# A change to a kernel

A Trainium2 kernel in raw Bass. Each change is traced through the code before it is run; then its result is given, and at the end why.

## The inputs

From the reference program:

~~~python
kernel_name = 'mk_macaron_d4_jaxref_r8_e13a2c'
~~~

The reference program's inputs, by name, type and shape:

~~~text
L0_attn_X: float32 [4, 512, 128]
L0_attn_Wq: float32 [128, 1024]
L0_attn_Wk: float32 [128, 1024]
L0_attn_Wv: float32 [128, 1024]
L0_attn_Wpost: float32 [1024, 128]
L0_ffn_gate_w: float32 [8, 128]
L0_ffn_w1: float32 [8, 128, 512]
L0_ffn_b1: float32 [8, 512]
L0_ffn_w2: float32 [8, 512, 128]
L0_ffn_b2: float32 [8, 128]
L1_attn_ln_g: float32 [128]
L1_attn_ln_b: float32 [128]
L1_attn_w_qkv: float32 [128, 384]
L1_attn_b_qkv: float32 [384]
L1_attn_w_rel: float32 [8, 16]
L1_attn_w_out: float32 [128, 128]
L1_attn_b_out: float32 [128]
L1_ffn_wqkv: float32 [2, 128, 1536]
L1_ffn_q_scale: float32 [2, 64]
L1_ffn_k_scale: float32 [2, 64]
L1_ffn_wo: float32 [2, 512, 128]
L1_ffn_ln_g: float32 [2, 128]
L1_ffn_ln_b: float32 [2, 128]
L1_ffn_w1: float32 [2, 128, 682]
L1_ffn_b1: float32 [2, 682]
L1_ffn_w2: float32 [2, 341, 128]
L1_ffn_b2: float32 [2, 128]
L2_attn_log_dt: float32 [128]
L2_attn_log_A_real: float32 [128, 32]
L2_attn_A_imag: float32 [128, 32]
L2_attn_C_real: float32 [128, 32]
L2_attn_C_imag: float32 [128, 32]
L2_attn_W: float32 [128, 128]
L2_attn_b: float32 [128]
L2_ffn_W_in: float32 [128, 128]
L2_ffn_in_norm_w: float32 [128]
L2_ffn_Wr: float32 [8, 128]
L2_ffn_expert_bias: float32 [8]
L2_ffn_Wg: float32 [8, 512, 128]
L2_ffn_Wu: float32 [8, 512, 128]
L2_ffn_Wd: float32 [8, 128, 512]
L2_ffn_enorm_w: float32 [8, 128]
L2_ffn_out_norm_w: float32 [128]
L2_ffn_W_out: float32 [128, 128]
L3_attn_WQ: float32 [16, 8, 128]
L3_attn_WK: float32 [16, 8, 128]
L3_attn_WV: float32 [16, 8, 128]
L3_attn_WO: float32 [16, 128, 8]
L3_ffn_gate_w: float32 [32, 128]
L3_ffn_w_gate_up: float32 [32, 128, 128]
L3_ffn_w_down: float32 [32, 64, 128]
L3_ffn_shared_w_gate_up: float32 [128, 128]
L3_ffn_shared_w_down: float32 [64, 128]
~~~

## The kernel

This version passes the check below. Parts that the changes do not touch are left out, as marked.

~~~python
import math
import numpy as np
import concourse.bass as bass
from concourse import mybir
from contextlib import ExitStack
F32 = mybir.dt.float32
ALU = mybir.AluOpType
ACT = mybir.ActivationFunctionType
X_AXIS = mybir.AxisListType.X
P = 128
BATCH, SEQ, DIM = 4, 512, 128
TOKENS = BATCH * SEQ
TILES = TOKENS // P
GROUPS = 4
GROUP = TOKENS // GROUPS
TPG = TILES // GROUPS
# ... lines 17 to 23 stand in the diff
        "lf_out_projected", "lf_scores", "lf_down", "lf_turned", "probs_turned", "scores"],
    "vector": [
        "moe0_hidden", "heads_done", "lf_rotated", "lf_out", "lf_added", "lf_probs_copied_dve",
        "lf_hidden", "lf_ffn_added", "s4_kernel", "att_added", "maxima", "probs_copied"],
    "scalar": [
        "probs", "lf_squared", "lf_keys", "lf_probs", "lf_probs_copied_act", "lf_out_copied"],
}
class Arena:
    def __init__(self, tensor, floats):
        self.tensor, self.floats, self.at = tensor, floats, 0
    def reset(self, at=0):
        self.at = at
    def take(self, *shape, parts=P):
        n = int(np.prod(shape))
        assert self.at + n <= self.floats, (self.at, n)
        view = self.tensor[0:parts, self.at:self.at + n]
        self.at += n
        if len(shape) == 2:
            view = view.rearrange("p (a b) -> p a b", a=shape[0])
        elif len(shape) == 3:
            view = view.rearrange("p (a b c) -> p a b c", a=shape[0], b=shape[1])
        elif len(shape) == 4:
            view = view.rearrange("p (a b c d) -> p a b c d", a=shape[0], b=shape[1], c=shape[2])
        return view
class Program:
    def __init__(self, nc, ctx, ins, out, scratch):
        self.nc, self.ins, self.out, self.scratch = nc, ins, out, scratch
        self.ctx = ctx
        self.x = ctx.enter_context(nc.sbuf_tensor("x", [P, TILES, DIM], F32))
        self.xn = ctx.enter_context(nc.sbuf_tensor("xn", [P, TILES, DIM], F32))
        self.xT = ctx.enter_context(nc.sbuf_tensor("xT", [P, TOKENS], F32))
        self.ident = ctx.enter_context(nc.sbuf_tensor("ident", [P, P], F32))
        self.stats = ctx.enter_context(nc.sbuf_tensor("stats", [P, TILES, 6], F32))
        self.moments = ctx.enter_context(nc.sbuf_tensor("moments", [P, TILES, 2], F32))
        self.ln_a = ctx.enter_context(nc.sbuf_tensor("ln_a", [P, TILES], F32))
        self.spare = ctx.enter_context(nc.sbuf_tensor("spare", [P, 1], F32))
        self.ln_b = ctx.enter_context(nc.sbuf_tensor("ln_b", [P, TILES], F32))
        floats = 45600
        self.arena = Arena(ctx.enter_context(nc.sbuf_tensor("arena", [P, floats], F32)), floats)
        self.ps = ctx.enter_context(nc.psum_tensor("ps", [P, 8, 512], F32))
        self.sems, self.blocks = {}, 0
    def sem(self, name):
        if name not in self.sems:
            self.sems[name] = self.ctx.enter_context(self.nc.semaphore(name))
        return self.sems[name]
def bc(ap, n):
    return ap.unsqueeze(2).broadcast_to([ap.shape[0], ap.shape[1], n])
def hold(k, eng, name, value):
    eng.wait_ge(k.sem(name), value)
    eng.sem_inc(k.sem("holds"), 1)
def use_table(k, a, function):
    a.activation(k.spare[:, :], k.ident[:, 0:1], function)
def norm_dve(k, v, n, src, dst, eps=LN_EPS, center=True):
    v.drain()
    for t in range(TILES):
        v.bn_stats(k.stats[:, t, :], src[:, t, :])
    v.drain()
    for t in range(TILES):
        v.bn_aggr(k.moments[:, t, :], k.stats[:, t, :])
    v.drain()
    mean, var = k.moments[:, :, 0], k.moments[:, :, 1]
    if not center:
        v.tensor_tensor(k.ln_a[:, :], mean, mean, ALU.mult)
        v.drain()
        v.tensor_tensor(k.moments[:, :, 1], k.ln_a[:, :], var, ALU.add)
        v.drain()
    v.tensor_scalar(k.ln_a[:, :], var, eps, None, ALU.add).then_inc(k.sem("ln_var"), 1)
    v.wait_ge(k.sem("ln_sd"), n + 1)
    v.reciprocal(k.ln_b[:, :], k.ln_b[:, :])
    v.drain()
    for t in range(TILES):
        if center:
            o = v.tensor_scalar(dst[:, t, :], src[:, t, :], k.moments[:, t, 0:1], k.ln_b[:, t:t + 1],
                                ALU.subtract, ALU.mult)
        else:
            o = v.tensor_scalar(dst[:, t, :], src[:, t, :], k.ln_b[:, t:t + 1], None, ALU.mult)
# ... lines 100 to 104 left out
def transpose_pe(k, pe, src, ln=None):
    for g in range(GROUPS):
        if ln is not None:
            pe.wait_ge(k.sem("ln_done"), ln * GROUPS + g + 1)
        for j in range(TPG):
            t = pe.transpose(k.ps[:, g, j * P:(j + 1) * P], src[:, g * TPG + j, :], k.ident[:, :])
        t.then_inc(k.sem("ln_transposed"), 1)
def transpose_act(k, a, n, dst, gain=None, shift=None):
    for g in range(GROUPS):
# ... lines 114 to 117 left out
        else:
            a.activation(to, k.ps[:, g, :], ACT.Identity, bias=shift, scale=gain).then_inc(k.sem("xT_ready"), 1)
# ... lines 120 to 123 left out
def add_back_pe(k, pe, n, yT):
    for g in range(GROUPS):
        pe.wait_ge(k.sem("y_evacuated"), n * GROUPS + g + 1)
        for j in range(TPG):
            t = pe.transpose(k.ps[:, 4 + g, j * P:(j + 1) * P],
                             yT[:, g * GROUP + j * P:g * GROUP + (j + 1) * P], k.ident[:, :])
# ... lines 130 to 142 left out
def first_of_largest(k, v, cur, best, mask, rank, top):
    experts = cur.shape[2]
    v.drain()
    v.tensor_reduce(best, cur, X_AXIS, ALU.max)
# ... lines 147 to 151 left out
    v.tensor_reduce(top, mask, X_AXIS, ALU.max)
# ... lines 153 to 155 left out
def gates_out_pe(k, pe, n, gates, chunks):
    pe.wait_ge(k.sem("gates_ready"), n + 1)
    flat = gates.rearrange("p e t -> p (e t)")
    for c in range(chunks):
        t = pe.transpose(k.ps[:, 5, c * P:(c + 1) * P], flat[:, c * P:(c + 1) * P], k.ident[:, :])
# ... lines 161 to 229 left out
                g, c = divmod(step, C0)
                if step >= 4:
                    pe.wait_ge(k.sem("moe0_relu"), at + step - 3)
                pe.matmul(k.ps[:, 4 + step % 4, :], w[:, c * P:(c + 1) * P],
                          k.xT[:, g * GROUP:(g + 1) * GROUP], start=True, stop=True)\
                    .then_inc(k.sem("moe0_up"), 1)
            for step in range(3):
                up(step)
            for step in range(STEPS0):
                if step + 3 < STEPS0:
                    up(step + 3)
                g, c = divmod(step, C0)
                pe.wait_ge(k.sem("moe0_hidden"), at + (step + 1 + LEAD))
                pe.matmul(k.ps[:, g, :], w[:, F0 + c * P:F0 + (c + 1) * P], b["hid"][:, step % 4, :],
                          start=False, stop=True, skip_group_check=True).then_inc(k.sem("moe0_down"), 1)
    add_back_pe(k, pe, k.back_calls[m], b["yT"])
def relu_moe_act(k, a, m, n, ln):
    b = relu_moe_layout(k)
    norm_act(k, a, ln)
    transpose_act(k, a, k.xt_calls[m], k.xT)
    a.wait_ge(k.sem("gate_shifted"), n + 1)
    a.activation(b["logits"], b["logits"], ACT.Exp).then_inc(k.sem("gate_exp"), 1)
    gates_out_act(k, a, k.gate_stores[m], b["rows"], 1, None, None)
    base = n * E0 * STEPS0
    with a.Fori(0, E0 // 2) as i:
        for s in range(2):
            at = base + i * (2 * STEPS0) + s * STEPS0
            a.wait_ge(k.sem("moe0_hidden"), at + LEAD)
            for step in range(STEPS0):
                c = step % C0
                a.wait_ge(k.sem("moe0_up"), at + step + 1)
                if step >= 4:
                    a.wait_ge(k.sem("moe0_hidden"), at + (step - 3 + LEAD))
                a.activation(b["relu"][:, step % 4, :], k.ps[:, 4 + step % 4, :], ACT.Relu,
                             bias=b["w"][:, s, 2 * F0 + c:2 * F0 + c + 1]).then_inc(k.sem("moe0_relu"), 1)
    a.wait_ge(k.sem("moe0_down"), LEAD + base + E0 * STEPS0)
    add_back_act(k, a, k.back_calls[m], b["yT"], 0.5)
def relu_moe_dve(k, v, m, n, ln):
    b = relu_moe_layout(k)
    norm_dve(k, v, ln, k.x[:, :, :], k.xn[:, :, :])
    gc = k.gate_calls[m]
    v.wait_ge(k.sem("gate_logits"), gc + 1)
    v.tensor_copy(b["logits"], k.ps[:, 4, 0:TILES * E0].rearrange("p (t e) -> p t e", t=TILES))
    first_of_largest(k, v, b["logits"], b["best"], b["mask"], b["rank"], b["top"])
    v.tensor_tensor(b["logits"], b["logits"], bc(b["best"], E0), ALU.subtract).then_inc(k.sem("gate_shifted"), 1)
    v.wait_ge(k.sem("gate_exp"), n + 1)
    v.tensor_reduce(b["sum"], b["logits"], X_AXIS, ALU.add)
    v.drain()
    v.reciprocal(b["sum"], b["sum"])
    v.drain()
    v.tensor_tensor(b["gates"].rearrange("p e t -> p t e"), b["mask"], bc(b["sum"], E0), ALU.mult)\
        .then_inc(k.sem("gates_ready"), 1)
    base = n * E0 * STEPS0
    wbase = 16 * E0 * n
    with v.Fori(0, E0 // 2) as i:
        for s in range(2):
            at = base + i * (2 * STEPS0) + s * STEPS0
            v.wait_ge(k.sem(f"moe0_w{s}"), wbase + 32 * i + 32)
            v.wait_ge(k.sem("moe0_down"), at + LEAD)
            for step in range(STEPS0):
                g = step // C0
                v.wait_ge(k.sem("moe0_relu"), at + step + 1)
                if step >= 4:
                    v.wait_ge(k.sem("moe0_down"), at + (step - 3 + LEAD))
                v.tensor_tensor(b["hid"][:, step % 4, :], b["relu"][:, step % 4, :],
                                b["gb"][:, s, g * GROUP:(g + 1) * GROUP], ALU.mult)\
                    .then_inc(k.sem("moe0_hidden"), 1)
    add_back_dve(k, v, k.back_calls[m])
HD0, HD1 = 64, 8
# ... lines 299 to 304 stand in the diff
        self.name, self.blocks, self.width, self.causal, self.bias = name, blocks, width, causal, bias
        self.heads = P // width
        self.hold = min(self.heads, 4)
        self.steps = self.hold * KTILES
        self.rounds = self.heads // self.hold
A0 = Attention("a0", 8, HD0)
A1 = Attention("a1", 1, HD1, bias=True)
A3 = Attention("a3", 1, HD1, causal=True)
def attention_layout(k, c):
    a = k.arena
    a.reset()
    b = {}
    b["w"] = a.take(3 * P)
    b["mask"] = a.take(c.heads)
# ... lines 319 to 332 stand in the diff
        b["w_rel"] = a.take(HEADS)[0:HD1, :]
        b["rel_pe"] = a.take(2 * SEQ)[0:HD1, :]
        b["rel"] = a.take(2 * SEQ)[0:HEADS, :]
    if c.blocks > 1:
        b["gelu"] = a.take(2, c.blocks * P)
        b["gT"] = a.take(2, c.blocks * P)
    else:
        b["attT"] = a.take(TOKENS)
    return b
def attention_sync(k, sp, m, n, ln, c):
    b = attention_layout(k, c)
    w = k.ins[c.name + "_w"]
    sp.wait_ge(k.sem("x_updated"), m + 1)
    ready = k.sem(c.name + "_loaded")
    sp.dma_start(b["mask"], k.ins[c.name + "_mask"]).then_inc(ready, 16)
    sp.dma_start(b["w_out"], k.ins[c.name + "_w_out"]).then_inc(ready, 16)
    sp.dma_start(b["tri"], k.ins["tri"]).then_inc(ready, 16)
    weights = k.sem("att_w")
    wb = k.att_blocks[m]
    def load(i):
        sp.dma_start(b["w"], w[bass.ds(i, 1), :, :].rearrange("a p c -> (a p) c")).then_inc(weights, 16)
    load(0)
    if c.blocks > 1:
        with sp.Fori(0, c.blocks - 1) as i:
            sp.wait_ge(k.sem("v_projected"), (wb + 1) * GROUPS + i * GROUPS)
            load(i + 1)
    if c.bias:
        sp.dma_start(b["vec"], k.ins["a1_vec"]).then_inc(ready, 16)
        sp.dma_start(b["v_bias"], k.ins["a1_v_bias"].partition_broadcast(P)).then_inc(ready, 16)
        sp.dma_start(b["out_bias"], k.ins["a1_out_bias"].partition_broadcast(P)).then_inc(ready, 16)
        sp.dma_start(b["w_rel"], k.ins["a1_w_rel"]).then_inc(k.sem("rel_loaded"), 16)
        sp.dma_start(b["rel_pe"], k.ins["rel_pe"]).then_inc(k.sem("rel_loaded"), 16)
        sp.wait_ge(k.sem("rel_ready"), 1)
        sp.dma_start(k.rel_dram, b["rel"]).then_inc(k.sem("rel_stored"), 16)
        sp.wait_ge(k.sem("rel_stored"), 16)
        shifted = bass.AP(tensor=k.rel_dram.tensor, offset=k.rel_dram.offset + P - 1,
                          ap=[[2 * SEQ, HEADS], [-1, P], [1, SPAN]])
        sp.dma_start(k.toeplitz_dram, shifted).then_inc(k.sem("toeplitz_stored"), 16)
        sp.wait_ge(k.sem("toeplitz_stored"), 16)
        with sp.Fori(0, BATCH) as bt:
            with sp.Fori(0, c.rounds) as r:
                for s in range(c.hold):
                    sp.wait_ge(k.sem("toeplitz_used"), bt * c.heads + r * c.hold + (s + 1))
                    src = k.toeplitz_dram[bass.ds(r * c.hold + s, 1), :, :].rearrange("h p m -> (h p) m")
                    sp.dma_start(b["toeplitz"][:, s, :], src).then_inc(k.sem(f"toeplitz{s}"), 16)
def attention_loops(eng, c, head0, block_of_heads, begin, iteration):
    if c.blocks > 1:
        with eng.Fori(0, c.blocks) as blk:
            head = head0 + blk * (BATCH * c.heads)
            block_of_heads(blk)
            begin(head, 0)
            with eng.Fori(0, BATCH - 1) as bt:
                iteration(head0 + blk * (BATCH * c.heads) + bt * c.heads, bt, 0, False)
            iteration(head + (BATCH - 1) * c.heads, BATCH - 1, 0, True)
    else:
        block_of_heads(0)
        with eng.Fori(0, BATCH) as bt:
            head = head0 + bt * c.heads
            begin(head, bt)
            with eng.Fori(0, c.rounds - 1) as r:
                iteration(head0 + bt * c.heads + r * c.hold, bt, r, False)
            iteration(head + (c.rounds - 1) * c.hold, bt, c.rounds - 1, True)
def attention_pe(k, pe, m, n, ln, c):
    b = attention_layout(k, c)
    head0, wb = k.att_calls[m] * HEAD_RUNS, k.att_blocks[m]
    transpose_pe(k, pe, k.xn, ln + (1 if c.bias else 0))
    pe.wait_ge(k.sem("xT_ready"), (k.xt_calls[m] + 1) * GROUPS)
    if c.bias:
        pe.wait_ge(k.sem("rel_loaded"), 32)
        for h in range(2):
            r = pe.matmul(k.ps[0:HEADS, 6 + h, :], b["w_rel"], b["rel_pe"][:, h * SEQ:(h + 1) * SEQ],
                          start=True, stop=True)
        r.then_inc(k.sem("rel_multiplied"), 1)
        pe.wait_ge(k.sem("rel_ready"), 1)
    pe.wait_ge(k.sem(c.name + "_loaded"), 16 * (6 if c.bias else 3))
    def block_of_heads(blk):
        pe.wait_ge(k.sem("att_w"), 16 * (wb + 1) + 16 * blk)
        pe.wait_ge(k.sem("heads_done"), LEAD + head0 + blk * (BATCH * c.heads))
        for g in range(GROUPS):
            xg = k.xT[:, g * GROUP:(g + 1) * GROUP]
            pe.matmul(k.ps[:, g, :], b["w"][:, 0:P], xg, start=True, stop=True).then_inc(k.sem("qk_projected"), 1)
            pe.matmul(k.ps[:, 4 + g, :], b["w"][:, P:2 * P], xg, start=True, stop=True)\
                .then_inc(k.sem("qk_projected"), 1)
        for g in range(GROUPS):
            pe.wait_ge(k.sem("qk_ready"), 8 * wb + 2 * g + 1 + 8 * blk)
            for j in range(TPG):
                t = g * TPG + j
                o = pe.matmul(k.ps[:, g, j * P:(j + 1) * P], k.xT[:, t * P:(t + 1) * P], b["w"][:, 2 * P:3 * P],
                              start=True, stop=True)
            o.then_inc(k.sem("v_projected"), 1)
        pe.wait_ge(k.sem("qk_ready"), 8 * (wb + 1) + 8 * blk)
        hold(k, pe, "v_ready", GROUPS * (wb + 1) + GROUPS * blk)
    def scores(head, bt, step):
        s, j = divmod(step % c.steps, KTILES)
        at = head * KTILES
# ... lines 428 to 441 stand in the diff
        at = head * KTILES
        def turn(step):
            tiles = step % KTILES + 1 if c.causal else KTILES
            pe.wait_ge(k.sem("probs"), at + (step + 1 + LEAD))
# ... lines 446 to 452 stand in the diff
            tiles = j + 1 if c.causal else KTILES
            pe.wait_ge(k.sem("probs_copied"), at + (step + 1 + LEAD))
            if j == 0:
                pe.wait_ge(k.sem("heads_done"), head + (s - 1 + LEAD))
            for t in range(tiles):
                o = pe.matmul(k.ps[:, 4 + s % 2, j * c.width:(j + 1) * c.width],
                              b["pT"][:, step % 2, t * P:(t + 1) * P],
                              b["v"].rearrange("p t d -> p (t d)")
                              [:, bass.ds(bt * SEQ + r * (c.hold * c.width) + (t * P + s * c.width), c.width)],
                              start=(t == 0), stop=(t == tiles - 1))
# ... lines 463 to 478 stand in the diff
        with pe.Fori(0, TILES // 2) as i:
            for s in range(2):
                pe.wait_ge(k.sem("att_gelu"), i * 2 + (s + 1))
                for h in range(2):
                    for j in range(4):
                        cc = 4 * h + j
                        o = pe.transpose(k.ps[:, 2 * s + h, j * P:(j + 1) * P],
                                         b["gelu"][:, s, cc * P:(cc + 1) * P], k.ident[:, :])
                    o.then_inc(k.sem("gelu_turned"), 1)
            for s in range(2):
                pe.wait_ge(k.sem("gelu_copied"), i * 4 + (2 * s + 2))
                pe.wait_ge(k.sem("att_added"), LEAD + i * 2)
                for cc in range(c.blocks):
                    o = pe.matmul(k.ps[:, 4 + s, 0:P], b["gT"][:, s, cc * P:(cc + 1) * P], b["w_out"][:, cc, :],
                                  start=(cc == 0), stop=(cc == c.blocks - 1))
                o.then_inc(k.sem("att_projected"), 1)
    else:
        for g in range(GROUPS):
            for j in range(TPG):
                t = g * TPG + j
                o = pe.transpose(k.ps[:, g, j * P:(j + 1) * P], b["att"][:, t, :], k.ident[:, :])
            o.then_inc(k.sem("att_turned"), 1)
        for g in range(GROUPS):
            pe.wait_ge(k.sem("att_copied"), (n + k.flat_calls[m]) * GROUPS + g + 1)
            for j in range(TPG):
                t = g * TPG + j
                o = pe.matmul(k.ps[:, 4 + g, j * P:(j + 1) * P], b["attT"][:, t * P:(t + 1) * P], b["w_out"][:, 0, :],
                              start=True, stop=True)
            o.then_inc(k.sem("flat_projected"), 1)
def attention_act(k, a, m, n, ln, c):
    b = attention_layout(k, c)
    head0, wb = k.att_calls[m] * HEAD_RUNS, k.att_blocks[m]
    norm_act(k, a, ln)
    if c.bias:
        norm_act(k, a, ln + 1)
        a.wait_ge(k.sem("a1_loaded"), 16 * 6)
        transpose_act(k, a, k.xt_calls[m], k.xT, b["vec"][:, 0:1], b["vec"][:, 1:2])
        a.wait_ge(k.sem("rel_multiplied"), 1)
        a.activation(b["rel"].rearrange("h (a b) -> h a b", a=2), k.ps[0:HEADS, 6:8, :], ACT.Copy)\
            .then_inc(k.sem("rel_ready"), 1)
    else:
        transpose_act(k, a, k.xt_calls[m], k.xT)
    def block_of_heads(blk):
        a.wait_ge(k.sem("heads_done"), LEAD + head0 + blk * (BATCH * c.heads))
        for g in range(GROUPS):
            for half, dst in enumerate((b["q"], b["k"])):
                a.wait_ge(k.sem("qk_projected"), 8 * wb + 2 * g + half + 1 + 8 * blk)
                to, src = dst[:, g * GROUP:(g + 1) * GROUP], k.ps[:, 4 * half + g, :]
                if c.bias:
                    o = a.activation(to, src, ACT.Identity, bias=b["vec"][:, 2 + half:3 + half])
                else:
                    o = a.activation(to, src, ACT.Copy)
                o.then_inc(k.sem("qk_ready"), 1)
    def iteration(head, bt, r, last):
        at = head * KTILES
# ... lines 534 to 542 stand in the diff
    attention_loops(a, c, head0, block_of_heads, lambda head, bt: None, iteration)
    a.wait_ge(k.sem("heads_done"), LEAD + head0 + HEAD_RUNS)
    if c.blocks > 1:
        use_table(k, a, ACT.Gelu)
        with a.Fori(0, TILES // 2) as i:
            for s in range(2):
                a.wait_ge(k.sem("gelu_turned"), LEAD + i * 4)
                a.activation(b["gelu"][:, s, :], b["att"][:, bass.ds(i * 2 + s, 1), :].rearrange("p a c -> p (a c)"),
                             ACT.Gelu).then_inc(k.sem("att_gelu"), 1)
            for s in range(2):
                for h in range(2):
                    a.wait_ge(k.sem("gelu_turned"), i * 4 + (2 * s + h + 1 + LEAD))
                    if s == 0 and h == 0:
                        a.wait_ge(k.sem("att_projected"), LEAD + i * 2)
                    a.activation(b["gT"][:, s, h * 512:(h + 1) * 512], k.ps[:, 2 * s + h, :], ACT.Copy)\
                        .then_inc(k.sem("gelu_copied"), 1)
    else:
        for g in range(GROUPS):
            a.wait_ge(k.sem("att_turned"), (n + k.flat_calls[m]) * GROUPS + g + 1)
            a.activation(b["attT"][:, g * GROUP:(g + 1) * GROUP], k.ps[:, g, :], ACT.Copy)\
                .then_inc(k.sem("att_copied"), 1)
def attention_dve(k, v, m, n, ln, c):
    b = attention_layout(k, c)
    head0, wb = k.att_calls[m] * HEAD_RUNS, k.att_blocks[m]
    norm_dve(k, v, ln, k.x[:, :, :], k.xn[:, :, :])
    if c.bias:
        norm_dve(k, v, ln + 1, k.xn[:, :, :], k.xn[:, :, :])
    v.wait_ge(k.sem(c.name + "_loaded"), 16 * (6 if c.bias else 3))
    def block_of_heads(blk):
        for g in range(GROUPS):
            v.wait_ge(k.sem("v_projected"), GROUPS * wb + g + 1 + GROUPS * blk)
            to, src = b["v"][:, g * TPG:(g + 1) * TPG, :], k.ps[:, g, :].rearrange("p (a b) -> p a b", a=TPG)
            if c.bias:
                o = v.tensor_tensor(to, src, b["v_bias"].unsqueeze(1).broadcast_to([P, TPG, P]), ALU.add)
            else:
                o = v.tensor_copy(to, src)
            o.then_inc(k.sem("v_ready"), 1)
        hold(k, v, "qk_ready", 8 * (wb + 1) + 8 * blk)
    def mask(head, bt, r, s):
        if s >= c.hold:
            v.wait_ge(k.sem("scores"), head * KTILES + ((s - c.hold + 1) * KTILES + LEAD))
        v.tensor_scalar(b["qm"][:, s % c.hold, :], b["q"][:, bass.ds(bt * SEQ, SEQ)],
                        b["mask"][:, bass.ds(r * c.hold + s % c.hold, 1)], None, ALU.mult)\
            .then_inc(k.sem("queries_masked"), 1)
    def maximum(head, step):
        at = head * KTILES
        s, j = divmod(step % c.steps, KTILES)
        cols = (j + 1) * P if c.causal else SEQ
        negmax = b["negmax"][:, step % c.steps:step % c.steps + 1]
        if c.bias:
# ... lines 593 to 601 stand in the diff
                v.drain()
# ... lines 603 to 609 stand in the diff
        at = head * KTILES
        def copy(step):
            cols = (step % KTILES + 1) * P if c.causal else SEQ
            v.wait_ge(k.sem("values"), at + (step - 1 + LEAD))
            v.wait_ge(k.sem("probs_turned"), at + (step + 1 + LEAD))
            v.tensor_copy(b["pT"][:, step % 2, 0:cols], k.ps[:, 2 + step % 2, 0:cols])\
                .then_inc(k.sem("probs_copied"), 1)
        def finish(s):
            total = b["sum"][:, KTILES * s:KTILES * s + KTILES]
            v.wait_ge(k.sem("values"), at + (KTILES * (s + 1) + LEAD))
            v.reciprocal(total, total)
            v.drain()
            col = r * (c.hold * c.width) + s * c.width
            if c.blocks > 1:
                col = blocks_loop["blk"] * P + col
            out = b["att"][:, bass.ds(bt * KTILES, KTILES), bass.ds(col, c.width)]
            v.tensor_tensor(out, k.ps[:, 4 + s % 2, 0:KTILES * c.width].rearrange("p (a b) -> p a b", a=KTILES),
                            bc(total, c.width), ALU.mult).then_inc(k.sem("heads_done"), 1)
        for step in range(c.steps):
            copy(step)
# ... lines 630 to 637 stand in the diff
            mask(head, bt + 1 if c.rounds == 1 else bt, r if c.rounds == 1 else r + 1, 2 * c.hold - 1)
        finish(c.hold - 1)
# ... lines 640 to 647 stand in the diff
    if c.bias:
        v.sem_inc(k.sem("toeplitz_used"), c.hold)
    attention_loops(v, c, head0, first_block, begin, iteration)
    if c.blocks > 1:
        v.tensor_tensor(k.x[:, :, :], k.x[:, :, :], k.xn[:, :, :], ALU.add)
        with v.Fori(0, TILES // 2) as i:
            for s in range(2):
                xt = k.x[:, bass.ds(i * 2 + s, 1), :].rearrange("p a d -> p (a d)")
                v.drain()
                v.wait_ge(k.sem("att_projected"), i * 2 + (s + 1 + LEAD))
                v.tensor_tensor(xt, k.ps[:, 4 + s, 0:P], xt, ALU.add).then_inc(k.sem("att_added"), 1)
        v.drain()
        v.tensor_copy(k.ln_a[:, :], k.x[:, :, 0]).then_inc(k.sem("x_updated"), 1)
    else:
        if c.bias:
            v.tensor_tensor(k.x[:, :, :], k.x[:, :, :], b["out_bias"].unsqueeze(1).broadcast_to([P, TILES, P]), ALU.add)
            v.drain()
        for g in range(GROUPS):
            v.wait_ge(k.sem("flat_projected"), (n + k.flat_calls[m]) * GROUPS + g + 1)
            xg = k.x[:, g * TPG:(g + 1) * TPG, :]
            o = v.tensor_tensor(xg, k.ps[:, 4 + g, :].rearrange("p (a b) -> p a b", a=TPG), xg, ALU.add)
        o.then_inc(k.sem("x_updated"), 1)
def lay_out_attention(a, i):
    import numpy as _np
    c, f = _np.ascontiguousarray, _np.float32
    feature = _np.arange(P)
    for at, n in ((A0, "a0"), (A1, "a1"), (A3, "a3")):
        a[n + "_mask"] = c((feature[:, None] // at.width == _np.arange(at.heads)[None, :]).astype(f)
                           * f(1.0 / math.sqrt(at.width)))
    a["tri"] = _np.where(feature[:, None] >= feature[None, :], f(0), f(-1e30)).astype(f)
    a["a0_w"] = c(_np.stack([i["L0_attn_Wq"], i["L0_attn_Wk"], i["L0_attn_Wv"]]).reshape(3, P, 8, P)
                  .transpose(2, 1, 0, 3).reshape(8, P, 3 * P))
    a["a0_w_out"] = c(i["L0_attn_Wpost"].reshape(8, P, P).transpose(1, 0, 2))
    a["a1_w"] = c(i["L1_attn_w_qkv"][None])
    a["a1_w_out"] = c(i["L1_attn_w_out"].reshape(P, 1, P))
    bq = i["L1_attn_b_qkv"].reshape(3, P)
    a["a1_vec"] = c(_np.stack([i["L1_attn_ln_g"], i["L1_attn_ln_b"], bq[0], bq[1]], axis=1))
    a["a1_v_bias"], a["a1_out_bias"], a["a1_w_rel"] = c(bq[2]), i["L1_attn_b_out"], i["L1_attn_w_rel"]
    a["a3_w"] = c(_np.stack([i["L3_attn_WQ"], i["L3_attn_WK"], i["L3_attn_WV"]]).reshape(3, P, P)
                  .transpose(2, 0, 1).reshape(1, P, 3 * P))
    a["a3_w_out"] = c(i["L3_attn_WO"].transpose(0, 2, 1).reshape(P, 1, P))
    pos = _np.arange(-(SEQ - 1), SEQ, dtype=f)[:, None]
    div = _np.exp(_np.arange(0, HD1, 2, dtype=f) * f(-math.log(10000.0) / HD1)).astype(f)
    angle = (pos * div).astype(_np.float64)
    pe = _np.zeros((2 * SEQ, HD1), f)
    pe[:2 * SEQ - 1, 0::2], pe[:2 * SEQ - 1, 1::2] = _np.sin(angle)[::-1], _np.cos(angle)[::-1]
    a["rel_pe"] = c(pe.T)
E2, F2 = 8, 512
C2 = F2 // P
W2_COLS = 3 * F2
STEPS2 = GROUPS * C2
def swiglu_layout(k):
    a = k.arena
    a.reset()
    b = {}
    b["small"] = a.take(2 * P + E2 + 32 + 2)
    b["w_in"], b["w_out"] = b["small"][:, 0:P], b["small"][:, P:2 * P]
    b["router"] = b["small"][:, 2 * P:2 * P + E2]
    b["gains"] = b["small"][:, 2 * P + E2 + 32:]
    b["rank"] = a.take(32)
    b["e_bias"] = a.take(E2)
    b["h"] = a.take(TILES, P)
    b["hT"] = a.take(TOKENS)
    b["sq"] = a.take(TILES, P)
    for name in ("logits", "cur", "mask1", "mask2", "pick"):
        b[name] = a.take(TILES, E2)
    b["best"], b["top"] = a.take(TILES), a.take(TILES)
    b["l"] = a.take(2, TILES)
    b["g"] = a.take(2, TILES)
    b["gates"] = a.take(E2, TILES)
# ... lines 718 to 749 left out
def project_back_pe(k, pe, b, n, src, w, signal):
    for g in range(GROUPS):
        for j in range(TPG):
            t = g * TPG + j
            o = pe.matmul(k.ps[:, 4 + g, j * P:(j + 1) * P], src[:, t * P:(t + 1) * P], w, start=True, stop=True)
# ... lines 755 to 806 left out
def swiglu_act(k, a, m, n, ln):
# ... lines 808 to 815 left out
    a.activation(b["g"], b["l"], ACT.Exp).then_inc(k.sem("pair_exp"), 1)
# ... lines 817 to 823 left out
        for step in range(STEPS2):
# ... lines 825 to 835 left out
def swiglu_dve(k, v, m, n, ln):
# ... lines 837 to 851 left out
    for r, mask in enumerate(("mask1", "mask2")):
        v.tensor_tensor(b["pick"], b["logits"], b[mask], ALU.mult)
        v.drain()
        v.tensor_reduce(b["l"][:, r, :], b["pick"], X_AXIS, ALU.add)
# ... lines 856 to 873 left out
    def output_norm(ee, e, s):
        v.wait_ge(k.sem("moe2_squared"), ee)
        v.tensor_reduce(b["ms"], b["sq"], X_AXIS, ALU.add)
# ... lines 877 to 928 left out
def small_layout(k):
# ... lines 930 to 936 left out
    for name in ("logits", "cur", "mask", "chosen", "probs"):
# ... lines 938 to 990 left out
        at = (n * UNITS + unit) * GROUPS
# ... lines 992 to 1005 left out
        for step in range(units * GROUPS):
# ... lines 1007 to 1014 left out
def small_act(k, a, m, n, ln):
# ... lines 1016 to 1019 left out
    a.activation(b["probs"], b["probs"], ACT.Exp).then_inc(k.sem("moe3_exp"), 1)
    gates_out_act(k, a, k.gate_stores[m], b["rows"], 4, None, None)
    def body(unit, units, i=None):
        at = (n * UNITS + unit) * GROUPS
        a.wait_ge(k.sem("moe3_multiplied"), at)
        for step in range(units * GROUPS):
# ... lines 1026 to 1034 left out
def small_dve(k, v, m, n, ln):
# ... lines 1036 to 1044 left out
    for r in range(TOP3):
        first_of_largest(k, v, b["cur"], b["best"], b["mask"], b["rank"], b["top"])
        if r == 0:
            v.tensor_tensor(b["probs"], b["logits"], bc(b["best"], E3), ALU.subtract)\
# ... lines 1049 to 1055 left out
    v.tensor_reduce(b["sum"], b["probs"], X_AXIS, ALU.add)
# ... lines 1057 to 1059 left out
    v.tensor_tensor(b["probs"], b["probs"], bc(b["sum"], E3), ALU.mult)
    v.drain()
    v.tensor_tensor(b["probs"], b["probs"], b["chosen"], ALU.mult)
    v.drain()
    v.tensor_reduce(b["sum"], b["probs"], X_AXIS, ALU.add)
# ... lines 1065 to 1067 left out
    v.tensor_tensor(b["probs"], b["probs"], bc(b["sum"], E3), ALU.mult)
# ... lines 1069 to 1071 left out
    v.tensor_tensor(b["gates"].rearrange("p e t -> p t e"), b["probs"], b["mask"], ALU.mult)\
        .then_inc(k.sem("gates_ready"), 1)
    def body(unit, units, i=None):
        at = (n * UNITS + unit) * GROUPS
        v.wait_ge(k.sem("moe3_down"), at)
        for step in range(units * GROUPS):
# ... lines 1078 to 1119 left out
def s4d_layout(k):
# ... lines 1121 to 1126 left out
    b["steps"] = half(RSTEP + QSTEPS)
# ... lines 1128 to 1147 left out
    b["bias"] = a.take(P)
# ... lines 1149 to 1156 left out
def s4d_sync(k, sp, m, n, ln):
# ... lines 1158 to 1162 left out
    sp.dma_start(b["steps"], k.ins["s4_steps"].partition_broadcast(H4)).then_inc(par, 16)
# ... lines 1164 to 1167 left out
    sp.dma_start(b["bias"], k.ins["s4_bias"].partition_broadcast(P)).then_inc(k.sem("s4_weights"), 16)
    sp.wait_ge(k.sem("s4_kernel"), LEAD + P // CHUNK4)
    src = b["k32"].rearrange("r (q a) d -> r q a d", a=4)
    for a_ in range(4):
        sp.dma_start(b["kt"][32 * a_:32 * a_ + 32, :, :], src[:, :, a_, :]).then_inc(k.sem("s4_kernel_moved"), 16)
# ... lines 1173 to 1216 left out
def s4d_act(k, a, m, n, ln):
    b = s4d_layout(k)
    a.wait_ge(k.sem("s4_exponents"), 1)
    a.activation(b["mag1"], b["zr"], ACT.Exp).then_inc(k.sem("s4_magnitudes"), 1)
    a.activation(b["magr"], b["magr"], ACT.Exp).then_inc(k.sem("s4_magnitudes"), 1)
    a.activation(b["magq"], b["magq"], ACT.Exp).then_inc(k.sem("s4_magnitudes"), 1)
# ... lines 1223 to 1235 left out
def s4d_dve(k, v, m, n, ln):
# ... lines 1237 to 1263 left out
    fine = b["steps"][:, 0:RSTEP].unsqueeze(1).broadcast_to([H4, P, RSTEP])
    coarse = b["steps"][:, RSTEP:].unsqueeze(1).broadcast_to([H4, P, QSTEPS])
# ... lines 1266 to 1344 left out
    v.tensor_tensor(k.x[:, :, :], k.x[:, :, :], b["bias"].unsqueeze(1).broadcast_to([P, TILES, P]), T.add)
# ... lines 1346 to 1351 left out
def lay_out_s4d(a, i):
# ... lines 1353 to 1360 left out
    steps, freq = _np.arange(SEQ), _np.arange(SEQ)
    angle = ((2 * freq[None, :] + 1) * steps[:, None] % (4 * SEQ)) * (TWO_PI / (4 * SEQ))
# ... lines 1363 to 1372 left out
CH = -(-HID // P)
KEYS, SEEN = 2 * P, WINDOW + P
HALVES = 2 * TPG
def local_layout(k):
# ... lines 1377 to 1402 left out
    b["qm"] = a.take(2, HEADSL, P)
# ... lines 1404 to 1406 left out
    b["negmax"] = a.take(2, 4)
# ... lines 1408 to 1447 left out
def local_pe(k, pe, m, n, ln):
    b = local_layout(k)
    for layer in range(LAYERS):
# ... lines 1451 to 1463 left out
        def sequence(bt, last):
            tile = ll * TILES + bt * TPG
            for t in range(TPG):
                if t + 3 < TPG or not last:
# ... lines 1468 to 1470 left out
                for c in range(2 * PAIRS):
                    o = pe.transpose(k.ps[:, 6 + c // PAIRS, c % PAIRS * P:(c % PAIRS + 1) * P],
                                     b["qr"][:, t % 2, c * P:(c + 1) * P], k.ident[:, :])
# ... lines 1474 to 1479 left out
        def scores(bt, u):
            at, tile, t = ll * BATCH * HALVES + bt * HALVES, ll * TILES + bt * TPG, u // 2
            if u % 2 == 0:
                pe.wait_ge(k.sem("lf_queries_masked"), tile + (t + 1))
            if u >= 2:
                pe.wait_ge(k.sem("lf_maxima"), at + (u - 1))
            for h in range(4):
                head = 4 * (u % 2) + h
                o = pe.matmul(k.ps[:, 2 * (u % 2) + h // 2, h % 2 * SEEN:(h % 2 + 1) * SEEN],
                              b["qm"][:, t % 2, head, :],
                              b["kT"].rearrange("p a c -> p (a c)")
                              [:, bass.ds(bt * SEQ + (head // 2 * (P + TOKENS) + t * P + KEYS - SEEN), SEEN)],
                              start=True, stop=True)
            o.then_inc(k.sem("lf_scores"), 1)
        def sequence(bt, last):
            at, tile = ll * BATCH * HALVES + bt * HALVES, ll * TILES + bt * TPG
            def turn(u):
# ... lines 1497 to 1499 left out
                for c in range(8):
                    o = pe.transpose(k.ps[:, 4 + c // 4, c % 4 * P:(c % 4 + 1) * P],
                                     b["p"][:, u % 2, c // 2, c % 2 * P:(c % 2 + 1) * P], k.ident[:, :])
                o.then_inc(k.sem("lf_probs_turned"), 1)
            def values(u):
# ... lines 1505 to 1509 left out
                for h in range(4):
                    head = 4 * (u % 2) + h
                    for c in range(2):
                        o = pe.matmul(k.ps[:, 6, head * HDL:(head + 1) * HDL],
                                      b["pT"][:, u % 2, h, c * P:(c + 1) * P],
                                      b["v"].rearrange("p t d -> p (t d)")
                                      [:, bass.ds(bt * (TPG * INNER) + ((t + c) * INNER + head * HDL), HDL)],
                                      start=(c == 0), stop=(c == 1))
                o.then_inc(k.sem("lf_values"), 1)
            def turn_out(t):
                pe.wait_ge(k.sem("lf_out"), tile + (t + 1 + LEAD))
                pe.wait_ge(k.sem("lf_added"), tile + (t + LEAD))
                for c in range(PAIRS):
                    o = pe.transpose(k.ps[:, 7, c * P:(c + 1) * P], b["o"][:, t % 2, c * P:(c + 1) * P], k.ident[:, :])
# ... lines 1524 to 1530 left out
            for u in range(HALVES):
                turn(u)
                if u + 2 < HALVES or not last:
                    scores(bt, u + 2)
# ... lines 1535 to 1541 left out
        scores(0, 0)
        scores(0, 1)
# ... lines 1544 to 1570 left out
def local_act(k, a, m, n, ln):
    b = local_layout(k)
    norm_act(k, a, ln)
    for layer in range(LAYERS):
# ... lines 1575 to 1592 left out
        def sequence(bt, last):
            tile = ll * TILES + bt * TPG
            for t in range(TPG):
                if t + 2 < TPG or not last:
                    keep(bt, tile, t + 2)
                if t + 1 < TPG or not last:
# ... lines 1599 to 1609 left out
        use_table(k, a, ACT.Exp)
        def exps(bt, u):
# ... lines 1612 to 1617 left out
            for h in range(4):
                o = a.activation(b["p"][:, u % 2, h, KEYS - SEEN:], b["s"][:, u % 2, h, :], ACT.Exp, scale=-1.0,
                                 bias=b["negmax"][:, u % 2, h:h + 1],
                                 accum_out=b["sum"][:, t % 2, 4 * (u % 2) + h:4 * (u % 2) + h + 1])
            o.then_inc(k.sem("lf_probs"), 1)
        def sequence(bt, last):
# ... lines 1624 to 1628 left out
            for u in range(HALVES):
                if u + 1 < HALVES or not last:
# ... lines 1631 to 1644 left out
        with a.Fori(0, GROUPS // 2) as i:
            at = ll * GROUPS * CH + i * (2 * CH)
            a.wait_ge(k.sem("lf_hidden"), at + LEAD)
            for step in range(2 * CH):
# ... lines 1649 to 1652 left out
                a.activation(b["ge"][:, step % 2, :], k.ps[:, 2 * (step % 2) + 1, :], ACT.Gelu,
                             bias=b["vec"][:, 2 + CH + c:3 + CH + c]).then_inc(k.sem("lf_gelu"), 1)
def local_dve(k, v, m, n, ln):
# ... lines 1656 to 1667 left out
    for layer in range(LAYERS):
# ... lines 1669 to 1682 left out
        def add_squares(tile, t):
            v.wait_ge(k.sem("lf_squared"), tile + (t + 1 + LEAD))
            v.tensor_reduce(b["norms"][:, t % 2, :], b["qsq"][:, t % 2, :].rearrange("p (h d) -> p h d", d=HDL), X_AXIS,
# ... lines 1686 to 1707 left out
        def sequence(bt, last):
            tile = ll * TILES + bt * TPG
            for t in range(TPG):
                if t + 1 < TPG or not last:
                    add_squares(tile, t + 1)
                if not last:
# ... lines 1714 to 1721 left out
        def queries(bt, t):
            for half in range(2):
                o = v.tensor_scalar(b["qm"][:, t % 2, :, :].rearrange("p (a h) c -> p a h c", h=2)[:, :, half, :],
# ... lines 1725 to 1727 left out
        def maxima(bt, u):
# ... lines 1729 to 1731 left out
            for h in range(4):
                o = v.tensor_tensor_reduce(b["s"][:, u % 2, h, :],
                                           k.ps[:, 2 * (u % 2) + h // 2, h % 2 * SEEN:(h % 2 + 1) * SEEN],
                                           b["mask"][:, min(u % HALVES // 2, 1), :], -1.0, 3.0e38, ALU.add, ALU.min,
                                           b["negmax"][:, u % 2, h:h + 1])
            o.then_inc(k.sem("lf_maxima"), 1)
        def sequence(bt, last):
# ... lines 1739 to 1757 left out
            for u in range(HALVES):
                t = u // 2
                copy(u)
                if u + 2 < HALVES or not last:
                    maxima(bt, u + 2)
                if u % 2:
# ... lines 1764 to 1766 left out
                    if t + 2 < TPG or not last:
# ... lines 1768 to 1771 left out
        maxima(0, 0)
        maxima(0, 1)
# ... lines 1774 to 1861 left out
def build(nc, ins, out, stages=STAGES):
    scratch = nc.dram_tensor("gates_dram", (32 * TILES, P), F32, kind="Internal").ap()
    with ExitStack() as ctx:
        k = Program(nc, ctx, ins, out, scratch)
        k.gates_dram = scratch
        k.toeplitz_dram = nc.dram_tensor("toeplitz_dram", (HEADS, P, SPAN), F32, kind="Internal").ap()
# ... lines 1868 to 1896 left out
        def _(sp):
            sp.dma_start(k.x[:, :, :], x_in).then_inc(k.sem("x_loaded"), 16)
            sp.dma_start(k.ident[:, :], ins["ident"]).then_inc(k.sem("x_loaded"), 16)
# ... lines 1900 to 1915 left out
def lay_out(i):
# ... lines 1917 to 1919 left out
    a = {"x": i["L0_attn_X"], "ident": _np.eye(P, dtype=f), "rank": _np.arange(32, 0, -1).astype(f)}
# ... lines 1921 to 1942 left out
~~~

## The check

Each version is built for the chip and then run in the instruction-level simulator with its race detector on. The run must end, and the outputs must be finite and agree with the reference within bounds. A version can fail by a data race, a semaphore race, a deadlock, NaN or inf, wrong values, a read of memory that it has not written, or a refusal by the build. The simulator fills memory that was never written with NaN and refuses most reads of bytes that still belong to an earlier tile.

## Change 1, to the kernel above

~~~diff
--- before.py
+++ after.py
@@ -17,7 +17,7 @@
 LN_EPS = 1e-5
 F32_EPS = float(np.finfo(np.float32).eps)
 NEG = -3.0e38
-LEAD = 2
+LEAD = 4
 LED = {
     "tensor": [
         "moe0_down", "values", "gelu_turned", "att_projected", "lf_projected", "lf_values",
@@ -299,6 +299,9 @@
 HEADS = 16
 HEAD_RUNS = BATCH * HEADS
 KTILES = SEQ // P
+SLOTS = 4
+AHEAD = SLOTS - 1
+SCORE_BANKS = (0, 1, 6, 7)
 SPAN = SEQ + KTILES * P - P
 class Attention:
     def __init__(self, name, blocks, width, causal=False, bias=False):
@@ -319,14 +322,14 @@
     b["q"], b["k"] = a.take(TOKENS), a.take(TOKENS)
     b["v"] = a.take(TILES, P)
     b["qm"] = a.take(c.hold, SEQ)
-    b["p"] = a.take(2, SEQ)
+    b["p"] = a.take(SLOTS, SEQ)
     b["pT"] = a.take(2, SEQ)
     b["negmax"], b["sum"] = a.take(c.steps), a.take(c.steps)
     b["att"] = a.take(TILES, c.blocks * P)
     b["w_out"] = a.take(c.blocks, P)
     b["tri"] = a.take(P)
     if c.bias:
-        b["s"] = a.take(2, SEQ)
+        b["s"] = a.take(SLOTS, SEQ)
         b["toeplitz"] = a.take(c.hold, SPAN)
         b["v_bias"], b["out_bias"] = a.take(P), a.take(P)
         b["vec"] = a.take(4)
@@ -428,14 +431,14 @@
         if j == 0:
             pe.wait_ge(k.sem("queries_masked"), head + (step // KTILES + 1))
         if c.bias:
-            pe.wait_ge(k.sem("maxima"), at + (step - 1 + LEAD))
+            pe.wait_ge(k.sem("maxima"), at + (step - AHEAD + LEAD))
         else:
-            pe.wait_ge(k.sem("probs"), at + (step - 1 + LEAD))
+            pe.wait_ge(k.sem("probs"), at + (step - AHEAD + LEAD))
         cols = (j + 1) * P if c.causal else SEQ
-        o = pe.matmul(k.ps[:, step % 2, 0:cols], b["qm"][:, s, j * P:(j + 1) * P],
+        o = pe.matmul(k.ps[:, SCORE_BANKS[step % SLOTS], 0:cols], b["qm"][:, s, j * P:(j + 1) * P],
                       b["k"][:, bass.ds(bt * SEQ, cols)], start=True, stop=not c.causal)
         if c.causal:
-            o = pe.matmul(k.ps[:, step % 2, j * P:(j + 1) * P], k.ident[:, :], b["tri"],
+            o = pe.matmul(k.ps[:, SCORE_BANKS[step % SLOTS], j * P:(j + 1) * P], k.ident[:, :], b["tri"],
                           start=False, stop=True)
         o.then_inc(k.sem("scores"), 1)
     def iteration(head, bt, r, last):
@@ -446,7 +449,7 @@
             pe.wait_ge(k.sem("probs_copied"), at + (step - 1 + LEAD))
             for t in range(tiles):
                 o = pe.transpose(k.ps[:, 2 + step % 2, t * P:(t + 1) * P],
-                                 b["p"][:, step % 2, t * P:(t + 1) * P], k.ident[:, :])
+                                 b["p"][:, step % SLOTS, t * P:(t + 1) * P], k.ident[:, :])
             o.then_inc(k.sem("probs_turned"), 1)
         def values(step):
             s, j = divmod(step, KTILES)
@@ -463,16 +466,16 @@
             o.then_inc(k.sem("values"), 1)
         for step in range(c.steps):
             turn(step)
-            if step + 2 < c.steps:
-                scores(head, bt, step + 2)
+            if step + AHEAD < c.steps:
+                scores(head, bt, step + AHEAD)
             elif not last:
-                scores(head, bt + (1 if c.rounds == 1 else 0), step + 2)
+                scores(head, bt + (1 if c.rounds == 1 else 0), step + AHEAD)
             if step >= 1:
                 values(step - 1)
         values(c.steps - 1)
     def begin(head, bt):
-        scores(head, bt, 0)
-        scores(head, bt, 1)
+        for step in range(AHEAD):
+            scores(head, bt, step)
     attention_loops(pe, c, head0, block_of_heads, begin, iteration)
     pe.wait_ge(k.sem("heads_done"), LEAD + head0 + HEAD_RUNS)
     if c.blocks > 1:
@@ -534,9 +537,9 @@
         for step in range(c.steps):
             cols = (step % KTILES + 1) * P if c.causal else SEQ
             a.wait_ge(k.sem("maxima"), at + (step + 1 + LEAD))
-            a.wait_ge(k.sem("probs_turned"), at + (step - 1 + LEAD))
-            src = b["s"][:, step % 2, :] if c.bias else k.ps[:, step % 2, 0:cols]
-            a.activation(b["p"][:, step % 2, 0:cols], src, ACT.Exp, bias=b["negmax"][:, step:step + 1],
+            a.wait_ge(k.sem("probs_turned"), at + (step - AHEAD + LEAD))
+            src = b["s"][:, step % SLOTS, :] if c.bias else k.ps[:, SCORE_BANKS[step % SLOTS], 0:cols]
+            a.activation(b["p"][:, step % SLOTS, 0:cols], src, ACT.Exp, bias=b["negmax"][:, step:step + 1],
                          scale=-1.0 if c.bias else 1.0, accum_out=b["sum"][:, step:step + 1])\
                 .then_inc(k.sem("probs"), 1)
     use_table(k, a, ACT.Exp)
@@ -593,9 +596,9 @@
             if j == 0:
                 v.wait_ge(k.sem(f"toeplitz{s}"), head * (16 // c.hold) + (16 - head0 * (16 // c.hold)
                                                                      + (16 if step >= c.steps else 0)))
-            v.wait_ge(k.sem("probs"), at + (step - 1 + LEAD))
+            v.wait_ge(k.sem("probs"), at + (step - AHEAD + LEAD))
             hold(k, v, "scores", at + (step + 1 + LEAD))
-            v.tensor_tensor_reduce(b["s"][:, step % 2, :], k.ps[:, step % 2, :],
+            v.tensor_tensor_reduce(b["s"][:, step % SLOTS, :], k.ps[:, SCORE_BANKS[step % SLOTS], :],
                                    b["toeplitz"][:, s, 384 - j * P:384 - j * P + SEQ], -1.0, 3.0e38,
                                    ALU.add, ALU.min, negmax).then_inc(k.sem("maxima"), 1)
             if j == KTILES - 1:
@@ -603,7 +606,7 @@
                 v.sem_inc(k.sem("toeplitz_used"), 1)
         else:
             v.wait_ge(k.sem("scores"), at + (step + 1 + LEAD))
-            v.tensor_reduce(negmax, k.ps[:, step % 2, 0:cols], X_AXIS, ALU.max, negate=True)\
+            v.tensor_reduce(negmax, k.ps[:, SCORE_BANKS[step % SLOTS], 0:cols], X_AXIS, ALU.max, negate=True)\
                 .then_inc(k.sem("maxima"), 1)
     blocks_loop = {}
     def iteration(head, bt, r, last):
@@ -630,8 +633,8 @@
             s, j = divmod(step, KTILES)
             if not last and j == KTILES - 3 and s:
                 mask(head, bt + 1 if c.rounds == 1 else bt, r if c.rounds == 1 else r + 1, c.hold + s - 1)
-            if step + 2 < c.steps or not last:
-                maximum(head, step + 2)
+            if step + AHEAD < c.steps or not last:
+                maximum(head, step + AHEAD)
             if j == 1 and s:
                 finish(s - 1)
         if not last:
@@ -640,8 +643,8 @@
     def begin(head, bt):
         for s in range(c.hold):
             mask(head, bt, 0, s)
-        maximum(head, 0)
-        maximum(head, 1)
+        for step in range(AHEAD):
+            maximum(head, step)
     def first_block(blk):
         blocks_loop["blk"] = blk
         block_of_heads(blk)
~~~

### Trace

1. The diff, hunk by hunk.
- `LEAD` goes from 2 to 4, the offset in waits on the semaphores listed in `LED`.
- New names: `SLOTS = 4`, `AHEAD = 3`, `SCORE_BANKS = (0, 1, 6, 7)`.
- `b["p"]` and `b["s"]` grow from 2 to 4 rows of `SEQ`.
- PE `scores`: back-waits become `step - AHEAD + LEAD`, and the output bank is `SCORE_BANKS[step % SLOTS]`.
- PE `turn` reads `p[step % SLOTS]`. Scores are issued 3 steps ahead, and `begin` issues 3.
- ACT: the `probs_turned` back-wait, source bank and `p` slot follow.
- DVE `maximum`: the `probs` back-wait, `s` slot and bank follow.
- DVE `iteration`: `maximum(head, step + AHEAD)`. `begin` runs 3 maxima.

2. Is `LEAD` = 4 consistent? The smallest printed target is step 0 with `step - AHEAD + LEAD` = 1. Printed waits on `LED` names all carry `LEAD` as a symbol. The code that pre-increments these semaphores is left out, so its form is not judged. `queries_masked` and `moe0_relu` are outside `LED`, and their waits carry no `LEAD`.

3. Does the arena hold the growth? For A0: 386 for weights and mask, 4096 for q and k, 2048 for v, 1024 for qm, 2048 for p, 1024 for pT, 16 for negmax and sum, 16384 for att, 1024 for w_out, 128 for tri, 4096 for gelu and gT. That is 32274 floats of 45600. A1 comes to about 24000. Both are far below the limit.

4. Slot reuse of `p`. ACT at step 4 writes slot 0 after `probs_turned` reaches `at + 1` (without `LEAD`), so `turn(0)` has read it. Step 7 needs a count of 4, which is `turn(3)`. In general the wait covers step − 4, matching four slots. The same arithmetic holds for the `s` rows (`probs` ≥ step − 3) and for the score banks: A1 waits `maxima`, A0 and A3 wait `probs`, whose exp is the last reader of the bank.

5. Are banks 6 and 7 free when scores first land there? `block_of_heads` writes q and k projections to banks 4 to 7. ACT evacuates them, and PE waits `qk_ready` at `8 * (wb + 1) + 8 * blk` before any score. A1's relative product in banks 6 and 7 is covered by `pe.wait_ge(k.sem("rel_ready"), 1)`. `values` uses only banks 4 and 5, and `turn` uses 2 and 3. The next block's projections wait for `heads_done`, and each finished head implies its exps are done. The banks are disjoint where they need to be.

6. Query masks. A0 has width 64, so `heads` = 2, `hold` = 2, `steps` = 8, `rounds` = 1. Step 8 belongs to s = 2 and needs `mask(2)`. DVE runs it at step 5 (s = 1, j = 1 = `KTILES - 3`), just above `maximum(head, 8)`. PE's `scores(8)` after `turn(5)` waits `queries_masked` at `head + 3`, which that mask supplies. `mask(2)` itself waits for scores 0 to 3, issued long before. Hence no cycle here. For hold 4, step 16 needs `mask(4)`, done at step 5, while `maximum(16)` is at step 13.

7. `negmax` is `step % c.steps`. For A0, `maximum(8)` overwrites column 0. It waits `scores(8)`, which waited for `probs` of step 4, and ACT's queue is strict FIFO with that count posted after exp 0. The old reader is done.

8. `sum` is also indexed modulo 8 on ACT: `accum_out=b["sum"][:, step:step + 1]`. Exp step 0 of the next iteration writes column 0. Its reader and rewriter is DVE `finish(0)`: `total = b["sum"][:, KTILES * s:KTILES * s + KTILES]`, then `v.reciprocal(total, total)`, then a multiply that reads `bc(total, c.width)`. Is exp 0 of the next iteration held until `finish(0)` is over?

9. DVE order at step 5 of an A0 iteration that is not last: `copy(5)`, `mask(2)`, `maximum(head, 8)`, and only then `if j == 1 and s: finish(s - 1)`, which is `finish(0)`. Before the change, step 5 held `maximum(7)` and `finish(0)`, and `maximum(8)` came at step 6. Its `maxima` increment then followed `finish(0)` on DVE; now it precedes it.

10. ACT's waits for that exp, with the next head's `at` equal to this `at` + 8: `maxima` ≥ next `at` + 1 + `LEAD`, met by `maximum(8)`; and `probs_turned` ≥ next `at` − 3 + `LEAD`, a count of 5, met by `turn(4)`. Neither carries `finish(0)`. No `heads_done` wait stands in the ACT `iteration`, whose whole loop is printed. ACT's own FIFO order adds only exps 5 to 7, whose maxima are earlier still.

11. Could PE give the order indirectly? The wait on `heads_done` in `values` at j = 0 for the next head comes after `scores(8)` and feeds nothing that this exp waits for. So ACT's accumulator write to `sum[:, 0]` and DVE's reciprocal and multiply on `sum[:, 0:4]` are unordered. The architecture page of the Trainium skill says engines run in parallel and synchronise only through semaphores. With bt = 0, head 0, this happens on the first iteration with `last` False; `maxima` for step 8 releases ACT while DVE goes on to `finish(0)`.

12. Does the hazard touch A1 and A3? There steps = 16, `maximum(16)` is at step 13 beside `finish(2)`, and `sum[0:4]` was consumed by `finish(0)` at step 5. `finish(3)` reads columns 12 to 15, rewritten only by the next iteration's later steps. Those two stay ordered.

13. The remaining readers: toeplitz slot 0 for step 16 was released after `maximum(3)`, and its load wait has the `16 if step >= c.steps` term. A0's `finish(1)` runs after the loop, before the next iteration's `maximum(4)`, so columns 4 to 7 are safe.

14. Weighing: space, banks, slots and masks hold. The sum column in A0 lost its order because the lookahead moved `maximum(8)` ahead of `finish(0)`. The accesses lack an ordering edge on every schedule, so the race detector should report it; a corrupted normaliser would be the value symptom. The forecast is a data race on `sum` between ACT and DVE.

Verdict before the run: it fails with a data race (chance of passing: 5 in 100).

### Result

The version failed with a data race.

~~~text
RaceCondition: Single-core race (core 0)
WRITE(arena) without proper synchronization with prior op WRITE(arena) which is DVE instruction #266, but this WRITE is only synchronized with DVE instructions through #265.
Prior Instruction I-1052 : DVE Reciprocal wait:S[values]>=R[DVE_tmp_994] out=[dt.float32@arena_set+10634:[[45600, 128], [1, 4]]] in=[dt.float32@arena_set+10634:[[45600, 128], [1, 4]]] 
Current Instruction I-16805 : ACT Activation wait:S[probs_turned]>=R[Activation_tmp_16802] out=[dt.float32@arena_set+7554:[[45600, 128], [1, 512]], dt.float32@arena_set+10634:[[45600, 128], [1, 1]]] in=[dt.float32@ps_set:[[4096, 128], [1, 512]], dt.float32@arena_set+10626:[[45600, 128], [1, 1]], 1, 0] func=ActivationFunctionType.Exp  update:S[probs]++1
~~~

## Trying a fix

Steps 8 to 11 found it: float 10634 is `sum` column 0, DVE #266 is the `v.reciprocal` of `finish(0)`, and I-16805 is the exp into `p` slot 0 at 7554, ordered only through #265. The repair must put `finish(0)` before `maximum(head, 8)`, whose `maxima` increment releases ACT.

~~~diff
--- before.py
+++ after.py
@@ -634,8 +634,8 @@
             if not last and j == KTILES - 3 and s:
                 mask(head, bt + 1 if c.rounds == 1 else bt, r if c.rounds == 1 else r + 1, c.hold + s - 1)
+            if j == 1 and s:
+                finish(s - 1)
             if step + AHEAD < c.steps or not last:
                 maximum(head, step + AHEAD)
-            if j == 1 and s:
-                finish(s - 1)
         if not last:
             mask(head, bt + 1 if c.rounds == 1 else bt, r if c.rounds == 1 else r + 1, 2 * c.hold - 1)
~~~

The exp's `maxima` wait now follows `finish(0)` on DVE, restoring the old order. The new risk is a cycle, but `finish(s - 1)` needs `values` of step 4s - 1, which PE issues before the `turn` that `copy(4s + 1)` has already awaited. No count or space changes. Columns 4 to 7 stay safe behind `finish(1)`. What remains is a fault hidden by the first, perhaps in left-out lines that assume the old `LEAD`. Chance of passing: 88 in 100.

The patched version passed the check.

The pass confirms that `finish(s - 1)` ahead of `maximum` closes the race; a chip was not tried. The patch cures the fault and keeps the four slots and the lookahead of three. The word "must" before the patch is too strong: a wait in the ACT `iteration` for the `heads_done` count of `finish(0)` before the next iteration's exp 0 would also order the two (not tried). It gives up starting `maximum(head, step + AHEAD)` ahead of that finish at such steps, also in A1 and A3, whose `sum` columns did not need it. The worry about left-out lines and the old `LEAD` did not come true in this check.

## Why change 1 failed

The deciding rule, from the architecture page of the Trainium skill, is that engines run in parallel and synchronise only through semaphores. In the kernel before, `step + 2` put `maximum(8)` at step 6, after `finish(0)`; that order alone protected the column. A chip could be harmed too: an early Exp would replace a softmax sum before its reciprocal (not run).

The trace in hindsight. The forecast was right, and steps 8 to 11 decided it. Step 5 has one false detail: the q projections go to banks 0 to 3 (`k.ps[:, g, :]`) and only the k projections go to banks 4 to 7; its conclusion about banks 6 and 7 stands. The message confirms the column and the engines; it does not name the iteration, so step 11's first-iteration case remains likely. Step 2 left the pre-increments unjudged, since they are left out; the patched version keeps `LEAD` at 4 and passes, which settles that for the simulator. Slots, banks and masks from steps 4 to 7 are likewise unchanged there.

To carry over. When a lookahead is deepened, check every buffer indexed modulo the iteration length, accumulator outputs included: where the next writer is on another engine than the last reader of the old value, at least one of the waits that hold back that writer must still count an increment that shows that reader complete.
